# A change to a kernel

A Trainium2 kernel in Tile. Each change is traced through the code before it is run; then its result is given, and at the end why.

## The inputs

The reference program's inputs, by name, type and shape:

~~~text
L0_attn_x: float32 [4, 1024, 256]
L0_attn_W_xproj: float32 [130, 256]
L0_attn_dt_bias: float32 [2]
L0_attn_A_log: float32 [2]
L0_attn_D: float32 [2]
L0_ffn_w1: float32 [256, 1024]
L0_ffn_b1: float32 [1024]
L0_ffn_w2: float32 [1024, 256]
L0_ffn_b2: float32 [256]
L1_attn_Wqkv: float32 [256, 768]
L1_attn_bqkv: float32 [768]
L1_attn_Wout: float32 [256, 256]
L1_attn_bout: float32 [256]
L1_attn_omega: float32 [2, 16, 16, 32]
L1_attn_quad_nodes: float32 [2]
L1_attn_quad_weights: float32 [2]
L1_ffn_router_w: float32 [8, 256]
L1_ffn_expert_bias: float32 [8]
L1_ffn_w1: float32 [8, 512, 256]
L1_ffn_w3: float32 [8, 512, 256]
L1_ffn_w2: float32 [8, 256, 512]
L1_ffn_sw1: float32 [2, 512, 256]
L1_ffn_sw3: float32 [2, 512, 256]
L1_ffn_sw2: float32 [2, 256, 512]
~~~

## The kernel

This version passes the check below. Parts that the changes do not touch are left out, as marked.

~~~python
from contextlib import ExitStack
from types import SimpleNamespace
import numpy as np
import concourse.bass as bass
import concourse.tile as tile
from concourse import mybir
from concourse._compat import with_exitstack
from concourse.masks import make_identity, make_lower_triangular, make_upper_triangular
F32 = mybir.dt.float32
I32 = mybir.dt.int32
AF = mybir.ActivationFunctionType
ALU = mybir.AluOpType
AX = mybir.AxisListType
NO_SYNC = mybir.DependencyInfo(mybir.DependencyClass.NoSync, mybir.DependencyReason.DATA)
P = 128
NB, T, D = 4, 1024, 256
TB = 512
NT = TB // P
NBLK = NB * T // TB
KC = D // P
NST, NH1 = 64, 2
HID0 = 1024
NH, HD, NF = 16, 16, 64
VW = 32
NE, NSH, HID = 8, 2, 512
NTOK = NB * T
NSLOT = (2 * NTOK + NE * (P - 1)) // P
LN_EPS = 1e-5
CLIP_LO = float(np.exp(-20.0))
_VEC = {}
# ... lines 31 to 36 left out
NVEC = _at
NVEC0 = _VEC["bqkv"].start
def _later(name):
    return slice(_VEC[name].start - NVEC0, _VEC[name].stop - NVEC0)
NCOL = HID0 // P + 2
PSUM_BANKS = (2, 2, 4)
@with_exitstack
def two_layers(ctx: ExitStack, tc: tile.TileContext, x, vecs, cols, wx, w1, w2, wqkv, wout, om, rw, moe, out):
    nc = tc.nc
    const = ctx.enter_context(tc.tile_pool(name="const", bufs=1))
    dram = ctx.enter_context(tc.tile_pool(name="dram", bufs=1, space=bass.MemoryType.DRAM))
    xp = ctx.enter_context(tc.tile_pool(name="xp", bufs=1))
    sm = ctx.enter_context(tc.tile_pool(name="sm", bufs=2))
    psum = [
        ctx.enter_context(tc.tile_pool(name=f"psum{n}", bufs=bufs, space=bass.MemoryType.PSUM))
        for n, bufs in enumerate(PSUM_BANKS)
    ]
    def bank(name, n):
        return psum[n].tile([P, 512], F32, tag="bank", name=name)
    xv = x.rearrange("b (n c p) d -> (b n) p c d", c=NT, p=P)
    xs = [xp.tile([P, NT, D], F32, tag=f"x{i}", name=f"x{i}") for i in range(NBLK)]
    l0_pool = tc.tile_pool(name="l0", bufs=1, side="right")
    wk0 = l0_pool.__enter__()
    wx_sb = wk0.tile([P, KC, 2 + 2 * NST], F32, name="wx_sb")
    vec0 = wk0.tile([P, NVEC0], F32, name="vec0")
    w1_sb = wk0.tile([P, KC, HID0], F32, name="w1_sb")
    w2_sb = wk0.tile([P, HID0 // P, D], F32, name="w2_sb")
    att_pool = tc.tile_pool(name="att", bufs=1)
    wka = att_pool.__enter__()
    wqkv_sb = wka.tile([P, KC, 3 * D], F32, name="wqkv_sb")
    wout_sb = wka.tile([P, KC, D], F32, name="wout_sb")
    om_sb = wka.tile([P, 2, P], F32, name="om_sb")
    vec = const.tile([P, NVEC - NVEC0], F32, name="vec")
    col = const.tile([P, NCOL], F32, name="col")
    rw_sb = const.tile([P, KC, NE], F32, name="rw_sb")
# ... lines 72 to 81 left out
    nc.sync.dma_start(out=wout_sb, in_=wout)
    nc.sync.dma_start(out=rw_sb, in_=rw)
    for i in range(2, NBLK):
        nc.sync.dma_start(out=xs[i], in_=xv[i])
    ident = const.tile([P, P], F32, name="ident")
    make_identity(nc, ident)
    mask_le = const.tile([P, P], F32, name="mask_le")
    make_upper_triangular(nc, mask_le)
    mask_gt = const.tile([P, P], F32, name="mask_gt")
    make_lower_triangular(nc, mask_gt, diag=False)
    ones = const.tile([P, P], F32, name="ones")
    nc.gpsimd.memset(ones, 1.0)
    mask_lt = const.tile([P, P], F32, name="mask_lt")
    make_upper_triangular(nc, mask_lt, diag=False)
    rev = const.tile([P, NE], F32, name="rev")
    for e in range(NE):
        nc.gpsimd.memset(rev[:, e : e + 1], float(NE - e))
    xg = dram.tile([NSLOT * P, D], F32, name="xg")
    yg = dram.tile([NSLOT * P, D], F32, name="yg")
    hot = const.tile([P, 2, NTOK // P, NE], F32, name="hot")
    wgt = const.tile([P, 2, NTOK // P], F32, name="wgt")
    ahead = const.tile([P, NTOK // P + 1, NE], F32, name="ahead")
    nc.gpsimd.memset(ahead[:, 0, :], 0.0)
    slot = const.tile([P, 2, NTOK // P], mybir.dt.int32, name="slot")
    whose = const.tile([1, NSLOT], mybir.dt.int32, name="whose")
    neg_a = const.tile([P, NH1], F32, name="neg_a")
    nc.scalar.activation(neg_a, vec0[:, _VEC["A_log"]], AF.Exp)
    nc.vector.tensor_scalar_mul(neg_a, neg_a, -1.0)
    d_plus = const.tile([P, NH1], F32, name="d_plus")
    nc.vector.tensor_scalar_add(d_plus, vec0[:, _VEC["D"]], 1.0)
    def rsqrt(v, shape, tag):
        r = sm.tile(shape, F32, tag=f"{tag}_r", name=f"{tag}_r")
        s = sm.tile(shape, F32, tag=f"{tag}_s", name=f"{tag}_s")
        nc.vector.tensor_single_scalar(s.bitcast(I32), v.bitcast(I32), 1, ALU.logical_shift_right)
        nc.vector.tensor_scalar(r.bitcast(I32), s.bitcast(I32), -1.0, float(0x5F3759DF), ALU.mult, ALU.add)
        for _ in range(3):
            nc.vector.scalar_tensor_tensor(s, r, -0.5, r, ALU.mult, ALU.mult)
            nc.vector.tensor_mul(s, s, v)
            nc.vector.scalar_tensor_tensor(r, s, 1.5, r, ALU.add, ALU.mult)
        return r
    def transposed(t, i, tiles, n, engines):
        width = len(tiles) * P
        engines = list(engines)
        for c0 in range(0, KC, 512 // width):
            chunks = range(c0, min(KC, c0 + 512 // width))
            ps = bank(f"ps_t{t.name}_{c0}", n)
            at = 0
            for c in chunks:
                for j in tiles:
                    nc.tensor.transpose(ps[:, at : at + P], xs[i][:, j, c * P : (c + 1) * P], ident)
                    at += P
            engines.pop(0)(t[:, c0 : chunks[-1] + 1, :].rearrange("p c t -> p (c t)"), ps[:, :at])
        return t
    def layernorm(i):
        st = sm.tile([P, NT, 6], F32, tag="ln_st", name=f"ln_st{i}")
        mv = sm.tile([P, NT, 2], F32, tag="ln_mv", name=f"ln_mv{i}")
        v = sm.tile([P, NT], F32, tag="ln_v", name=f"ln_v{i}")
        for j in range(NT):
            nc.vector.bn_stats(st[:, j, :], xs[i][:, j, :])
            nc.vector.bn_aggr(mv[:, j, :], st[:, j, :])
        nc.vector.tensor_scalar_add(v, mv[:, :, 1], LN_EPS)
        r = rsqrt(v, [P, NT], "ln")
        for j in range(NT):
            nc.vector.tensor_scalar(
                xs[i][:, j, :], xs[i][:, j, :], mv[:, j, 0:1], r[:, j : j + 1], ALU.subtract, ALU.mult
            )
    tasks = []
    class Task:
        def __init__(self, run, cost, rank, after=(), pool=None, banks=0, hold=1.5):
            self.run, self.cost, self.rank, self.after = run, cost, rank, [d for d in after if d[0] is not None]
            self.pool, self.banks, self.hold, self.end = pool, banks, hold, None
            tasks.append(self)
# ... lines 154 to 174 left out
    states = [None] * NB
    ssd_end, ffn_end, proj_end, tail_end = {}, {}, {}, {}
    def ssd_block(i, wk):
        x_i = xs[i]
        v = SimpleNamespace(am={}, bs={}, wt={}, y={})
        def small(tag):
            return sm.tile([P, NT, NH1], F32, tag=f"ssd_{tag}", name=f"ssd_{tag}{i}")
        def turn_x():
            v.xt = wk.tile([P, KC, TB], F32, tag="xt", name=f"xt{i}")
            transposed(v.xt, i, range(NT), 0, (nc.vector.tensor_copy, nc.scalar.copy))
            v.bcT = wk.tile([NST, 2, TB], F32, tag="bcT", name=f"bcT{i}", bufs=2)
        def project(s):
            ps = bank(f"ps_bc{i}_{s}", 0)
            for k in range(KC):
                nc.tensor.matmul(
                    ps[:NST, :],
                    wx_sb[:, k, NH1 + s * NST : NH1 + (s + 1) * NST],
                    v.xt[:, k, :],
                    start=(k == 0),
                    stop=(k == KC - 1),
                )
            nc.scalar.copy(v.bcT[:, s, :], ps[:NST, :])
        def steps():
            ps = bank(f"ps_dtb{i}", 0).rearrange("p (j n) -> p j n", j=NT)
# ... lines 199 to 207 left out
            dtb = v.dtb = wk.tile([P, NT, NH1 + NST], F32, tag="dtb", name=f"dtb{i}", bufs=2)
            nc.scalar.copy(dtb, ps[:, :, : NH1 + NST])
            z, e, w, w2, q, dt, a = v.chain = [small(t) for t in ("z", "e", "w", "w2", "q", "dt", "a")]
            bias = vec0[:, _VEC["dt_bias"]].unsqueeze(1).to_broadcast([P, NT, NH1])
# ... lines 212 to 219 left out
            for n in (15.0, 13.0, 11.0, 9.0, 7.0, 5.0, 3.0):
                nc.vector.scalar_tensor_tensor(q, q, 1.0 / n, w2, ALU.add, ALU.mult)
            nc.vector.scalar_tensor_tensor(q, q, 1.0, w, ALU.add, ALU.mult)
            nc.vector.tensor_scalar_max(z, z, 0.0)
            nc.vector.scalar_tensor_tensor(dt, q, 2.0, z, ALU.mult, ALU.add)
            nc.vector.tensor_mul(a, dt, neg_a.unsqueeze(1).to_broadcast([P, NT, NH1]))
        def sums():
            dt, a = v.chain[5:]
            ps = bank(f"ps_cum{i}", 0)
            af = a.rearrange("p j h -> p (j h)")
            n8 = NT * NH1
            for s, m in enumerate((mask_le, mask_gt, ones)):
                nc.tensor.matmul(ps[:, s * n8 : (s + 1) * n8], m, af, start=True, stop=True)
            ex = v.ex = sm.tile([P, 3, NT, NH1], F32, tag="ssd_ex", name=f"ssd_ex{i}")
            nc.scalar.activation(ex.rearrange("p s j h -> p (s j h)"), ps[:, : 3 * n8], AF.Exp)
            dts = v.dts = small("dts")
            nc.vector.tensor_mul(dts, dt, ex[:, 1])
            shade(0)
        def shade(j):
            v.am[j] = wk.tile([P, NH1, P], F32, tag="am", name=f"am{i}_{j}", bufs=2)
            v.bs[j] = wk.tile([P, NH1, NST], F32, tag="bs", name=f"bs{i}_{j}", bufs=2)
            for h in range(NH1):
                nc.gpsimd.tensor_scalar_mul(v.am[j][:, h, :], mask_gt, v.chain[6][:, j, h : h + 1])
            for h in range(NH1):
                nc.gpsimd.tensor_scalar_mul(v.bs[j][:, h, :], v.dtb[:, j, NH1:], v.dts[:, j, h : h + 1])
        def weights(j):
            tok = slice(j * P, (j + 1) * P)
# ... lines 247 to 250 left out
            sc = wk.tile([P, P], F32, tag="sc", name=f"sc{i}_{j}", bufs=2)
            dec = wk.tile([P, NH1, P], F32, tag="dec", name=f"dec{i}_{j}", bufs=2)
            nc.scalar.activation(dec.rearrange("p h l -> p (h l)"), ps[:, P : (1 + NH1) * P], AF.Exp)
            nc.vector.tensor_mul(sc, ps[:, :P], mask_le)
            v.wt[j] = wk.tile([P, NH1, P], F32, tag="wt", name=f"wt{i}_{j}", bufs=2)
# ... lines 256 to 261 left out
        def outputs(j):
            state = states[i // 2]
            tok = slice(j * P, (j + 1) * P)
            first = i % 2 == 0 and j == 0
            ps_y = bank(f"ps_y{i}_{j}", 0)
            for h in range(NH1):
                nc.tensor.matmul(
                    ps_y[:, h * P : (h + 1) * P],
                    v.wt[j][:, h, :],
                    x_i[:, j, h * P : (h + 1) * P],
                    start=True,
                    stop=True,
                )
            if not first:
                nc.tensor.matmul(
                    ps_y[:, D : 2 * D], v.bcT[:, 1, tok], state.rearrange("n h p -> n (h p)"), start=True, stop=True
                )
            v.y[j] = ps_y
        def advance(j):
            state = states[i // 2]
            first, last = i % 2 == 0 and j == 0, i % 2 == 1 and j == NT - 1
            if not last:
# ... lines 284 to 292 left out
                new = wk.tile([NST, NH1, P], F32, tag="state", name=f"state{i}_{j}", bufs=2)
                if first:
                    nc.vector.tensor_copy(new.rearrange("n h p -> n (h p)"), ps_s[:NST, :D])
                else:
                    for h in range(NH1):
                        nc.vector.scalar_tensor_tensor(
# ... lines 299 to 302 left out
                            ALU.mult,
                            ALU.add,
                        )
                states[i // 2] = new
            ps_y = v.y[j]
            for h in range(NH1):
                xh = x_i[:, j, h * P : (h + 1) * P]
                nc.vector.scalar_tensor_tensor(
                    xh, xh, d_plus[:, h : h + 1], ps_y[:, h * P : (h + 1) * P], ALU.mult, ALU.add
                )
                if not first:
                    nc.vector.scalar_tensor_tensor(
                        xh, ps_y[:, D + h * P : D + (h + 1) * P], v.ex[:, 0, j, h : h + 1], xh, ALU.mult, ALU.add
                    )
            if j == NT - 1:
                layernorm(i)
        r = i
        t_x = Task(turn_x, 0.9, r, [(ssd_end.get(i - 1), 0.0)], 0, 2)
        t_b = Task(lambda: project(0), 1.8, r + 0.1, [(t_x, 1.7)], 0, 1)
        t_c = Task(lambda: project(1), 1.8, r + 0.2, [(t_x, 1.7)], 0, 1)
        t_d = Task(steps, 1.8, r + 0.05, [(t_x, 1.7)], 0, 1)
        t_u = Task(sums, 0.7, r + 0.3, [(t_d, 6.5)], 0, 1, 1.0)
        t_s = None
        for j in range(NT):
            s = r + 0.3 + 0.15 * j
            t_w = Task(lambda j=j: weights(j), 0.7, s, [(t_c, 1.5), (t_b, 1.5), (t_u, 4.0), (t_s, 0.0)], 0, 1, 2.0)
            t_y = Task(lambda j=j: outputs(j), 0.9, s + 0.1, [(t_w, 2.8), (t_s, 1.5), (ssd_end.get(i - 1), 1.5)], 0, 1, 2.5)
            t_s = Task(lambda j=j: advance(j), 0.5, s + 0.1, [(t_y, 0.0)], 0, 1, 1.5)
        ssd_end[i] = t_s
    def ffn_block(i, wk):
        v = SimpleNamespace(ps=None)
        def turn_x():
            v.xT = wk.tile([P, KC, TB], F32, tag="xT", name=f"xT{i}")
            transposed(v.xT, i, range(NT), 1, (nc.vector.tensor_copy, nc.scalar.copy))
            v.hT = wk.tile([P, HID0 // P, TB], F32, tag="hT", name=f"hT{i}")
        def hidden(ms):
            for m in ms:
                ps = bank(f"ps_h{i}_{m}", 1)
                for k in range(KC):
                    nc.tensor.matmul(
                        ps, w1_sb[:, k, m * P : (m + 1) * P], v.xT[:, k, :], start=(k == 0), stop=(k == KC - 1)
                    )
                nc.scalar.activation(v.hT[:, m, :], ps, AF.Gelu, bias=col[:, m : m + 1])
        def outputs(j):
            if j == 0:
                b2 = vec0[:, _VEC["b2"]].unsqueeze(1).to_broadcast([P, NT, D])
                nc.gpsimd.tensor_add(xs[i], xs[i], b2)
            if j % 2 == 0:
                v.ps = bank(f"ps_f{i}_{j}", 1).rearrange("p (s d) -> p s d", s=2)
            for m in range(HID0 // P):
                nc.tensor.matmul(
                    v.ps[:, j % 2, :],
                    v.hT[:, m, j * P : (j + 1) * P],
                    w2_sb[:, m, :],
                    start=(m == 0),
                    stop=(m == HID0 // P - 1),
                )
            if j % 2 == 1:
                nc.vector.tensor_add(xs[i][:, j - 1 : j + 1, :], v.ps, xs[i][:, j - 1 : j + 1, :])
            if j == NT - 1:
                layernorm(i)
        r = i + 1.4
        last = Task(turn_x, 0.9, r, [(ssd_end[i], 10.0), (ffn_end.get(i - 1), 0.0)], 1, 2)
        wait = 1.7
        for n in range(2):
            last = Task(lambda n=n: hidden(range(4 * n, 4 * n + 4)), 7.0, r + 0.25 * n, [(last, wait)], 1, 2, 1.0)
            wait = 0.0
        wait = 1.2
        for j in range(NT):
            last = Task(lambda j=j: outputs(j), 3.5, r + 0.5 + 0.12 * j, [(last, wait)], 1, (j + 1) % 2, 1.5)
            wait = 0.0
        ffn_end[i] = last
    front, used_end, feat_end, at_tile = {}, {}, {}, {}
    TH = TB // 2
    NJ = NT // 2
    def attn_front(hb, wk):
        i, j0 = hb // 2, hb % 2 * NJ
        v = SimpleNamespace()
        bq = vec[:, _later("bqkv")]
        def turn_x():
            v.xT = wk.tile([P, KC, TH], F32, tag="xTa", name=f"xTa{hb}", bufs=2)
            transposed(v.xT, i, range(j0, j0 + NJ), 2, (nc.scalar.copy,))
            v.qk = wk.tile([P, NJ, 2 * D], F32, tag="qk", name=f"qk{hb}", bufs=2)
            v.sq = wk.tile([P, NJ, 2 * D], F32, tag="qkT", name=f"sq{hb}", bufs=1)
            v.v1 = wk.tile([P, NJ, NH, VW], F32, tag="v1", name=f"v1{hb}", bufs=2)
            nc.gpsimd.memset(v.v1[:, :, :, HD:], 0.0)
            nc.gpsimd.memset(v.v1[:, :, :, HD : HD + 1], 1.0)
        def project(j):
            ps = bank(f"ps_qk{hb}_{j}", 2)
            for k in range(KC):
                nc.tensor.matmul(
                    ps, v.xT[:, k, j * P : (j + 1) * P], wqkv_sb[:, k, : 2 * D], start=(k == 0), stop=(k == KC - 1)
                )
            nc.vector.tensor_add(v.qk[:, j, :], ps, bq[:, : 2 * D])
            nc.gpsimd.tensor_mul(v.sq[:, j, :], v.qk[:, j, :], v.qk[:, j, :])
            if j < NJ - 1:
                return
            ss = sm.tile([P, NJ * 2 * NH], F32, tag="ss", name=f"ss{hb}")
            nc.vector.tensor_reduce(ss, v.sq.rearrange("p j (h e) -> p (j h) e", e=HD), AX.X, ALU.add)
            nc.vector.tensor_scalar_max(ss, ss, 1e-24)
            rn = rsqrt(ss, [P, NJ * 2 * NH], "qkn").rearrange("p (j h) -> p j h", j=NJ)
            for j in range(NJ):
                qkh = v.qk[:, j, :].rearrange("p (h e) -> p h e", e=HD)
                nc.gpsimd.tensor_mul(qkh, qkh, rn[:, j, :].unsqueeze(2).to_broadcast([P, 2 * NH, HD]))
        def values():
            ps = bank(f"ps_v{hb}", 2).rearrange("p (j d) -> p j d", j=NJ)
            for j in range(NJ):
                for k in range(KC):
                    nc.tensor.matmul(
                        ps[:, j, :],
                        v.xT[:, k, j * P : (j + 1) * P],
                        wqkv_sb[:, k, 2 * D :],
                        start=(k == 0),
                        stop=(k == KC - 1),
                    )
            for j in range(NJ):
                nc.vector.tensor_add(
                    v.v1[:, j, :, :HD],
                    ps[:, j, :].rearrange("p (h e) -> p h e", e=HD),
                    bq[:, 2 * D :].rearrange("p (h e) -> p h e", e=HD),
                )
        def turn_qk(s):
            if s == 1:
                v.qkT = wk.tile([P, 4, TH], F32, tag="qkT", name=f"qkT{hb}", bufs=1)
            ps = bank(f"ps_qkT{hb}_{s}", 2)
            for q in range(2):
                for j in range(NJ):
                    at = (q * NJ + j) * P
                    c = 2 * s + q
                    nc.tensor.transpose(ps[:, at : at + P], v.qk[:, j, c * P : (c + 1) * P], ident)
            nc.scalar.copy(v.qkT[:, 2 * s : 2 * s + 2, :].rearrange("p c t -> p (c t)"), ps)
        def features(s):
            ft = wk.tile([P, 4, 2, TH], F32, tag="qkf", name=f"{'qk'[s]}f{hb}", bufs=4)
            front.setdefault(hb, {})[s] = ft
            front[hb]["v"] = v.v1
            ps = [bank(f"ps_p{hb}_{s}{r}", 2) for r in range(4)]
            for q in range(2):
                for r in range(4):
                    rows = slice(r * 2 * HD, (r + 1) * 2 * HD)
                    nc.tensor.matmul(
                        ps[r][:, q * TH : (q + 1) * TH],
                        om_sb[rows, q, :],
                        v.qkT[rows, 2 * s + q, :],
                        start=True,
                        stop=True,
                    )
            for r in range(4):
                f = ft[:, r].rearrange("p q t -> p (q t)")
                if r % 2 == 0:
                    nc.vector.tensor_scalar(f, ps[r], fcap, ffloor, ALU.min, ALU.max)
                    nc.scalar.activation(f, f, AF.Exp, bias=fbias)
                    if s == 0:
                        nc.gpsimd.tensor_scalar_mul(f, f, csq)
                else:
                    nc.scalar.activation(f, ps[r], AF.Relu, bias=fcap, scale=-1.0)
                    nc.scalar.activation(f, f, AF.Exp, bias=twenty, scale=-1.0)
                    if s == 0:
                        nc.gpsimd.tensor_scalar(f, f, CLIP_LO, csq, ALU.max, ALU.mult)
                    else:
                        nc.vector.tensor_scalar_max(f, f, CLIP_LO)
        r = hb / 2 + 2.0
        used = used_end.get(hb - 2)
        t_x = Task(turn_x, 0.45, r, [(ffn_end[i], 10.0), (used, 0.0), (constants, 0.0)], 2, 1)
        t_q = Task(lambda: project(0), 1.8, r, [(t_x, 1.3)], 2, 1)
        t_q = Task(lambda: project(1), 1.8, r, [(t_q, 0.0), (feat_end.get(hb - 1), 0.0)], 2, 1)
        t_v = Task(values, 1.8, r + 0.1, [(t_x, 1.3)], 2, 1)
        t_k = Task(lambda: turn_qk(1), 0.45, r + 0.2, [(t_q, 9.0)], 2, 1)
        t_q = Task(lambda: turn_qk(0), 0.45, r + 0.2, [(t_k, 0.0)], 2, 1)
        t_k = Task(lambda: features(1), 0.95, r + 0.3, [(t_k, 1.5), (used, 0.0)], 2, 4, 2.5)
        feat_end[hb] = Task(lambda: features(0), 0.95, r + 0.3, [(t_q, 1.5), (t_k, 0.0), (t_v, 0.0)], 2, 4, 2.5)
    def attn_back(hb, wk):
        i, j0 = hb // 2, hb % 2 * NJ
        sc, kt, o, oT = {}, {}, {}, {}
        def scores(j):
            qf, kf = front[hb][0], front[hb][1]
            if j == 0:
                bout = vec[:, _later("bout")].unsqueeze(1).to_broadcast([P, NJ, D])
                nc.gpsimd.tensor_add(xs[i][:, j0 : j0 + NJ, :], xs[i][:, j0 : j0 + NJ, :], bout)
            tok = slice(j * P, (j + 1) * P)
            sc[j] = []
            for q in range(2):
                ps = [bank(f"ps_sc{hb}_{j}_{q}{s}", 2) for s in range(2)]
                for r in range(4):
                    for s in range(2):
                        rows = slice(s * NF, (s + 1) * NF)
                        nc.tensor.matmul(
                            ps[s][:, r * P : (r + 1) * P], kf[rows, r, q, tok], qf[rows, r, q, tok], start=True, stop=True
                        )
                t = wk.tile([P, 8, P], F32, tag="sc", name=f"sc{hb}_{j}_{q}", bufs=2)
                mask = mask_le.unsqueeze(1).to_broadcast([P, 4, P])
                for s in range(2):
                    t_s = t[:, 4 * s : 4 * s + 4, :]
                    ps_s = ps[s].rearrange("p (r t) -> p r t", t=P)
                    if (q, s) == (0, 0):
                        nc.scalar.copy(t_s, ps_s)
                        nc.gpsimd.tensor_mul(t_s, t_s, mask)
                    else:
                        nc.vector.tensor_mul(t_s, ps_s, mask)
                sc[j].append(t)
        def turn_keys(j):
            kf = front[hb][1]
            tok = slice(j * P, (j + 1) * P)
            kt[j] = wk.tile([P, 2, 4 * P], F32, tag="kt", name=f"kt{hb}_{j}", bufs=1)
            for q in range(2):
                ps = bank(f"ps_k{hb}_{j}_{q}", 2)
                for r in range(4):
                    nc.tensor.transpose(ps[:, r * P : (r + 1) * P], kf[:, r, q, tok], ident)
                nc.scalar.copy(kt[j][:, q, :], ps)
        def outputs(j):
            qf, v1 = front[hb][0], front[hb]["v"]
            tok = slice(j * P, (j + 1) * P)
            first = hb % 4 == 0 and j == 0
            ps_o = bank(f"ps_o{hb}_{j}", 2)
            for g in range(4):
                for own in ((True,) if first else (False, True)):
                    for c in range(4):
                        h = 4 * g + c
                        f, s = h // 2, h % 2
                        nc.tensor.matmul(
                            ps_o[c * VW : (c + 1) * VW, g * P : (g + 1) * P],
                            v1[:, j, h, :] if own else kv[:, h, :],
                            sc[j][f // 4][:, 4 * s + f % 4, :] if own else qf[:, f % 4, f // 4, tok],
                            start=first or not own,
                            stop=own,
                        )
            o[j] = wk.tile([P, 4 * P], F32, tag="oraw", name=f"oraw{hb}_{j}", bufs=2)
            nc.scalar.copy(o[j], ps_o)
        def advance(j):
            v1 = front[hb]["v"]
            ps_v = bank(f"ps_s{hb}_{j}", 2)
            for q in range(2):
                for s in range(2):
                    for r in range(4):
                        nc.tensor.matmul(
                            ps_v[r * VW : (r + 1) * VW, (2 * q + s) * NF : (2 * q + s + 1) * NF],
                            v1[:, j, 8 * q + 2 * r + s, :],
                            kt[j][:, q, r * P + s * NF : r * P + (s + 1) * NF],
                            start=True,
# ... lines 541 to 546 left out
        def turn_state(j):
            ps_kv = bank(f"ps_kv{hb}_{j}", 2)
            for q in range(2):
                nc.tensor.transpose(ps_kv[:, q * P : (q + 1) * P], state[:, q * 2 * NF : (q + 1) * 2 * NF], ident)
            for s in range(2):
                rows = slice(s * NF, (s + 1) * NF)
                nc.scalar.copy(
                    kv[rows].rearrange("p (f s) e -> p f s e", s=2)[:, :, s, :],
                    ps_kv[rows, : 2 * P].rearrange("p (f e) -> p f e", e=VW),
                )
        def turn(j):
            ps = bank(f"ps_to{hb}_{j}", 2)
            for g in range(4):
                nc.tensor.transpose(ps[:, g * P : (g + 1) * P], o[j][:, g * P : (g + 1) * P], ident)
            oh = ps.rearrange("p (h e) -> p h e", e=VW)
            den = sm.tile([P, NH], F32, tag="den", name=f"den{hb}_{j}")
            nc.vector.tensor_scalar_max(den.unsqueeze(2), oh[:, :, HD : HD + 1], 1e-6)
            nc.vector.reciprocal(den, den)
            o[j] = wk.tile([P, D], F32, tag="o", name=f"o{hb}_{j}", bufs=2)
            nc.vector.tensor_mul(
                o[j].rearrange("p (h e) -> p h e", e=HD), oh[:, :, :HD], den.unsqueeze(2).to_broadcast([P, NH, HD])
            )
        def turn_back(j):
            ps = bank(f"ps_oT{hb}_{j}", 2)
            for c in range(KC):
                nc.tensor.transpose(ps[:, c * P : (c + 1) * P], o[j][:, c * P : (c + 1) * P], ident)
            oT[j] = wk.tile([P, KC, P], F32, tag="oT", name=f"oT{hb}_{j}", bufs=2)
            nc.scalar.copy(oT[j].rearrange("p c t -> p (c t)"), ps[:, :D])
        def project(j):
            ps = bank(f"ps_w{hb}_{j}", 2)
            for c in range(KC):
                nc.tensor.matmul(ps[:, :D], oT[j][:, c, :], wout_sb[:, c, :], start=(c == 0), stop=(c == KC - 1))
            x_j = xs[i][:, j0 + j, :]
            nc.vector.tensor_add(x_j, ps[:, :D], x_j)
            if hb % 2 == 1 and j == NJ - 1:
                layernorm(i)
        for j in range(NJ):
            n = NJ * hb + j
            r = hb / 2 + 2.4 + 0.25 * j
            before = at_tile.get(n - 1, {})
            far = at_tile.get(n - 2, {})
            last = hb % 4 == 3 and j == NJ - 1
            t_c = Task(lambda j=j: scores(j), 1.8, r, [(feat_end[hb], 7.0), (before.get("o"), 0.0)], 2, 4, 2.0)
            t_k = Task(lambda j=j: turn_keys(j), 0.9, r + 0.01, [(feat_end[hb], 3.0), (before.get("s"), 0.0)], 2, 2)
            t_o = Task(
                lambda j=j: outputs(j), 2.0, r + 0.02, [(t_c, 3.5), (before.get("kv"), 1.5), (far.get("to"), 0.0)], 2, 1, 1.2
            )
            at_tile[n] = dict(o=t_o)
            if not last:
                t_s = at_tile[n]["s"] = Task(lambda j=j: advance(j), 0.5, r + 0.03, [(t_k, 1.8), (before.get("kv"), 0.0)], 2, 1)
                at_tile[n]["kv"] = Task(lambda j=j: turn_state(j), 0.25, r - 0.1, [(t_s, 1.5), (t_o, 0.0)], 2, 1)
            t_t = at_tile[n]["to"] = Task(lambda j=j: turn(j), 0.45, r + 0.04, [(t_o, 1.3), (far.get("oT"), 0.0)], 2, 1, 1.8)
            t_t = at_tile[n]["oT"] = Task(lambda j=j: turn_back(j), 0.25, r, [(t_t, 2.2), (far.get("w"), 0.0)], 2, 1)
            t_w = at_tile[n]["w"] = Task(lambda j=j: project(j), 0.9, r, [(t_t, 1.3)], 2, 1)
        used_end[hb], proj_end[hb] = t_o, t_w
    def attn_tail(i, wk):
        v = SimpleNamespace()
        def turn_x():
            v.xT = wk.tile([P, KC, TB], F32, tag="xTr", name=f"xTr{i}")
            transposed(v.xT, i, range(NT), 2, (nc.scalar.copy, nc.scalar.copy))
        r = i + 3.6
        t_x = Task(turn_x, 0.9, r, [(proj_end[2 * i + 1], 10.0), (tail_end.get(i - 1), 0.0)], 2, 2)
        tail_end[i] = Task(lambda: router(i, v.xT), 1.8, r, [(t_x, 2.0)], 2, 1)
    def router(i, xT):
        shape = [P, NT, NE]
        at = slice(i * NT, (i + 1) * NT)
        def small(tag, width=NE):
            return sm.tile([P, NT, width], F32, tag=f"rt_{tag}", name=f"rt_{tag}{i}")
        ps = bank(f"ps_r{i}", 2)[:, : NT * NE].rearrange("p (j e) -> p j e", e=NE)
        for j in range(NT):
            for k in range(KC):
                nc.tensor.matmul(
                    ps[:, j, :], xT[:, k, j * P : (j + 1) * P], rw_sb[:, k, :], start=(k == 0), stop=(k == KC - 1)
                )
        lg = small("lg")
        nc.vector.tensor_add(lg, ps, vec[:, _later("rb")].unsqueeze(1).to_broadcast(shape))
        revb = rev.unsqueeze(1).to_broadcast(shape)
        tops = []
        for n in range(2):
            m, eq, pos = small(f"m{n}", 1), small(f"eq{n}"), small(f"pos{n}", 1)
            nc.vector.tensor_reduce(m, lg, AX.X, ALU.max)
            nc.vector.tensor_tensor(eq, lg, m.to_broadcast(shape), ALU.is_equal)
            nc.vector.tensor_mul(eq, eq, revb)
            nc.vector.tensor_reduce(pos, eq, AX.X, ALU.max)
            nc.vector.tensor_tensor(hot[:, n, at, :], eq, pos.to_broadcast(shape), ALU.is_equal)
            if n == 0:
                nc.vector.scalar_tensor_tensor(lg, hot[:, 0, at, :], -3.0e38, lg, ALU.mult, ALU.add)
            tops.append(m)
        e, r = small("e", 1), small("r", 1)
        nc.vector.tensor_sub(e, tops[1], tops[0])
        nc.scalar.activation(e, e, AF.Exp)
        nc.vector.tensor_scalar_add(r, e, 1.0)
        nc.vector.reciprocal(wgt[:, 0, at].unsqueeze(2), r)
        nc.vector.tensor_mul(wgt[:, 1, at].unsqueeze(2), e, wgt[:, 0, at].unsqueeze(2))
        sel = small("sel")
        nc.vector.tensor_add(sel, hot[:, 0, at, :], hot[:, 1, at, :])
        for j in range(NT):
            t = i * NT + j
            nc.vector.tensor_add(ahead[:, t + 1, :], ahead[:, t, :], sel[:, j, :])
    def dispatch(wk):
        step128 = wk.tile([P, NTOK // P], F32, name="step128")
        nc.gpsimd.iota(
            step128, [[P, NTOK // P]], base=0, channel_multiplier=0, allow_small_or_imprecise_dtypes=True
        )
        tile_no = wk.tile([1, NSLOT], F32, name="tile_no")
        nc.gpsimd.iota(tile_no, [[1, NSLOT]], base=0, channel_multiplier=0, allow_small_or_imprecise_dtypes=True)
        shape = [P, NTOK // P, NE]
        sel = wk.tile(shape, F32, name="sel")
# ... lines 655 to 658 left out
        ps = bank("ps_n", 2)[:, :NE]
        nc.tensor.matmul(ps, ones, ahead[:, NTOK // P, :], start=True, stop=True)
        n_e = sm.tile([P, NE], F32, name="n_e")
        nc.vector.tensor_copy(n_e, ps)
        full = wk.tile([P, NE, NTOK // P], F32, name="full")
# ... lines 664 to 667 left out
        run = [sm.tile([P, 2 * NE], F32, name=f"run{n}") for n in range(2)]
        for r in run:
            nc.vector.memset(r, 0.0)
        nc.vector.tensor_reduce(run[0][:, NE + 1 :], full[:, : NE - 1, :], AX.X, ALU.add)
        for s, n in enumerate((1, 2, 4)):
            a, b = run[s % 2], run[(s + 1) % 2]
            nc.vector.tensor_add(b[:, NE:], a[:, NE:], a[:, NE - n : 2 * NE - n])
        first = run[1][:, NE:]
        after = wk.tile([1, NSLOT, NE - 1], F32, name="after")
        nc.vector.tensor_tensor(
            after,
            tile_no.unsqueeze(2).to_broadcast([1, NSLOT, NE - 1]),
            first[:1, 1:].unsqueeze(1).to_broadcast([1, NSLOT, NE - 1]),
            ALU.is_ge,
        )
        own = wk.tile([1, NSLOT], F32, name="own")
        nc.vector.tensor_reduce(own, after, AX.X, ALU.add)
        nc.vector.tensor_copy(whose, own)
        base = sm.tile([P, NE], F32, name="base")
        nc.vector.tensor_scalar_mul(base, first, float(P))
        at = wk.tile(shape, F32, name="at")
        nc.vector.tensor_add(at, place.rearrange("p (t e) -> p t e", e=NE), base.unsqueeze(1).to_broadcast(shape))
        for n in range(2):
            mine = wk.tile(shape, F32, tag="mine", name=f"mine{n}", bufs=2)
            nc.vector.tensor_mul(mine, hot[:, n], at)
            sf = wk.tile([P, NTOK // P], F32, tag="sf", name=f"sf{n}", bufs=2)
            nc.vector.tensor_reduce(sf, mine, AX.X, ALU.add)
            nc.vector.tensor_copy(slot[:, n, :], sf)
        for i in range(NBLK):
            for j in range(NT):
                for n in range(2):
                    t = i * NT + j
                    ins = nc.gpsimd.indirect_dma_start(
                        out=xg,
                        out_offset=bass.IndirectOffsetOnAxis(ap=slot[:, n, t : t + 1], axis=0),
# ... lines 703 to 707 left out
    def shared_jobs(blocks, wk, w, n_bank, into=None):
        def hidden(i, n, xT):
            gT = wk.tile([P, HID // P, TB], F32, tag="gT", name=f"gT{n}_{i}", bufs=2)
            for m in range(HID // P):
                ps = [bank(f"ps_g{n}_{i}_{m}_{s}", n_bank[s]) for s in range(2)]
                for s in range(2):
                    for k in range(KC):
                        nc.tensor.matmul(
                            ps[s],
                            w[n][:, 2 * s + k, m * P : (m + 1) * P],
                            xT[:, k, :],
                            start=(k == 0),
                            stop=(k == KC - 1),
                        )
                sl = wk.tile([P, TB], F32, tag="sl", name=f"sl{n}_{i}_{m}", bufs=2)
# ... lines 723 to 748 left out
        for i in blocks:
            xT = wk.tile([P, KC, TB], F32, tag="xTs", name=f"xTs{i}")
            transposed(xT, i, range(NT), n_bank[0], (nc.scalar.copy, nc.vector.tensor_copy))
            yield 1.0
            for n in range(NSH):
                gT = yield from hidden(i, n, xT)
                if due:
                    yield from output(*due)
                due = i, n, gT
        yield from output(*due)
    def slot_tiles(w13, w2, wk):
        xeT, ge, geT, of = {}, {}, {}, {}
        def turn(s):
            xe = wk.tile([P, D], F32, tag="xe", name=f"xe{s}", bufs=4)
            nc.sync.dma_start(out=xe, in_=xg[s * P : (s + 1) * P, :])
            ps = bank(f"ps_xe{s}", 0)
            for c in range(KC):
                nc.tensor.transpose(ps[:, c * P : (c + 1) * P], xe[:, c * P : (c + 1) * P], ident)
            xeT[s] = wk.tile([P, KC, P], F32, tag="xeT", name=f"xeT{s}", bufs=2)
            nc.scalar.copy(xeT[s].rearrange("p c t -> p (c t)"), ps[:, :D])
        def hidden(s):
            e = of[s] = nc.tensor.value_load(whose[:1, s : s + 1], min_val=0, max_val=NE - 1)
# ... lines 771 to 780 left out
            se = wk.tile([P, HID], F32, tag="se", name=f"se{s}", bufs=2)
            nc.scalar.activation(se, pg[0], AF.Silu)
            ge[s] = wk.tile([P, HID], F32, tag="ge", name=f"ge{s}", bufs=2)
            nc.vector.tensor_mul(ge[s], se, pg[1])
        def turn_hidden(s):
            ps = bank(f"ps_gT{s}", 1)
            for m in range(HID // P):
                nc.tensor.transpose(ps[:, m * P : (m + 1) * P], ge[s][:, m * P : (m + 1) * P], ident)
            geT[s] = wk.tile([P, HID // P, P], F32, tag="geT", name=f"geT{s}", bufs=2)
            nc.vector.tensor_copy(geT[s].rearrange("p m t -> p (m t)"), ps)
        def output(s):
# ... lines 792 to 800 left out
            ye = wk.tile([P, D], F32, tag="ye", name=f"ye{s}", bufs=2)
            nc.scalar.copy(ye, ps[:, :D])
            nc.sync.dma_start(out=yg[s * P : (s + 1) * P, :], in_=ye)
        turn(0)
        for s in range(NSLOT):
            hidden(s)
            if s > 0:
                output(s - 1)
            if s < NSLOT - 1:
                turn(s + 1)
            turn_hidden(s)
        output(NSLOT - 1)
    def combine_block(i, wk):
        for j in range(NT):
            t = i * NT + j
            for n in range(2):
                y = wk.tile([P, D], F32, tag="y", name=f"y{t}_{n}", bufs=8)
                nc.gpsimd.indirect_dma_start(
                    out=y,
                    out_offset=None,
# ... lines 821 to 823 left out
                x_j = xs[i][:, j, :]
                nc.vector.scalar_tensor_tensor(x_j, y, wgt[:, n, t : t + 1], x_j, ALU.mult, ALU.add)
        layernorm(i)
        nc.sync.dma_start(out=out.rearrange("b (n c p) d -> (b n) p c d", c=NT, p=P)[i], in_=xs[i])
    node, weight = col[:, NCOL - 2 : NCOL - 1], col[:, NCOL - 1 : NCOL]
    fcap = const.tile([P, 1], F32, name="fcap")
    ffloor = const.tile([P, 1], F32, name="ffloor")
    fbias = const.tile([P, 1], F32, name="fbias")
    csq = const.tile([P, 1], F32, name="csq")
    twenty = const.tile([P, 1], F32, name="twenty")
    nc.gpsimd.memset(twenty, 20.0)
    kv = wka.tile([P, NH, VW], F32, name="kv")
    nc.gpsimd.memset(kv, 0.0)
    state = wka.tile([P, 4 * NF], F32, name="state")
    def attn_constants():
        v, s, r = (sm.tile([P, P], F32, tag=f"nd_{t}", name=f"nd_{t}", bufs=1) for t in "vsr")
        nc.vector.tensor_scalar(v, vec[:, _later("node")], 0.0, 2.0, ALU.max, ALU.mult)
        nc.scalar.activation(s, v, AF.Sqrt)
        nc.vector.tensor_scalar_max(r, s, 1e-30)
        nc.vector.reciprocal(r, r)
        nc.vector.tensor_mul(r, r, v)
        nc.vector.tensor_add(s, s, r)
        nc.vector.tensor_scalar_mul(s, s, 0.5)
        nc.vector.tensor_mul(om_sb, om_sb, s.unsqueeze(1).to_broadcast([P, 2, P]))
        nc.vector.tensor_scalar_add(fcap, node, 20.0)
        nc.vector.tensor_scalar_add(ffloor, node, -20.0)
        nc.vector.tensor_scalar_mul(fbias, node, -1.0)
        nc.vector.tensor_scalar(csq, weight, 0.0, 1.0 / 32.0, ALU.max, ALU.mult)
    def fill_slots(wk):
        zero = wk.tile([P, 1024], F32, name="zero")
        nc.gpsimd.memset(zero, 0.0)
        rows = xg.rearrange("(p n) d -> p (n d)", p=P)
        for c in range(0, NSLOT * D, 1024):
            n = min(1024, NSLOT * D - c)
            tc.keep_in_program_order(nc.scalar.dma_start(out=rows[:, c : c + n], in_=zero[:, :n]))
    early, sent = [0], [1, 2, 3]
    with tc.manual_schedule(engines={mybir.EngineType.PE}):
        for i in range(NBLK):
            ssd_block(i, wk0)
            ffn_block(i, wk0)
        constants = Task(attn_constants, 0.0, 1.0, [(ssd_end[0], 0.0)])
        Task(lambda: fill_slots(wk0), 0.0, 2.0, [(ffn_end[0], 0.0)])
        for hb in range(2 * NBLK):
            attn_front(hb, wka)
            attn_back(hb, wka)
            if hb % 2 == 1:
                attn_tail(hb // 2, wka)
        second = SimpleNamespace()
        def open_second():
            l0_pool.__exit__(None, None, None)
            second.ww = tc.tile_pool(name="l1w", bufs=1, side="right")
            ww = second.ww.__enter__()
            second.w = [ww.tile([P, 6, HID], F32, tag="w", name=f"w{n}", bufs=NSH) for n in range(NSH)]
            for n in range(NSH):
                nc.sync.dma_start(out=second.w[n], in_=moe[n])
            second.own = tc.tile_pool(name="l1o", bufs=1, side="right")
            own = second.own.__enter__()
            second.own_x = {i: own.tile([P, NT, D], F32, tag=f"own{i}", name=f"own{i}") for i in early}
            second.ws = tc.tile_pool(name="l1s", bufs=1, side="right")
            ws = second.wk = second.ws.__enter__()
            second.jobs = shared_jobs(early, ws, second.w, (0, 1), second.own_x)
        last = Task(open_second, 0.0, 0.0, [(ffn_end[NBLK - 1], 0.0)])
        wait = 20.0
        for k in range(1 + len(early) * NSH * 6):
            last = Task(lambda: next(second.jobs), 3.5, 100.0, [(last, wait)])
            wait = 0.0
        trace_tasks()
        for _ in second.jobs:
# ... lines 892 to 894 left out
        wr_pool = tc.tile_pool(name="l1r", bufs=1)
        wr = wr_pool.__enter__()
        w13 = wr.tile([P, NE * 4 * HID], F32, name="w13")
        w2e = wr.tile([P, NE * 2 * HID], F32, name="w2e")
# ... lines 899 to 909 left out
        for i in early:
            nc.gpsimd.tensor_add(xs[i], xs[i], own_x[i])
        for _ in shared_jobs(sent, ws, w, (0, 1)):
            pass
        second.ws.__exit__(None, None, None)
        second.own.__exit__(None, None, None)
        with tc.tile_pool(name="l1e", bufs=1, side="right") as ws:
            slot_tiles(w13, w2e, ws)
        with tc.tile_pool(name="l1c", bufs=1, side="right") as ws:
# ... lines 919 to 924 left out
def _rows(w):
    w = np.asarray(w)
    return w.reshape(-1, P, w.shape[-1]).transpose(1, 0, 2)
def _layout(g):
    omega = g["L1_attn_omega"]
    om = np.zeros((P, 2, P), omega.dtype)
    for h in range(NH):
        r0, c0 = (h % 8) * HD, (h % 2) * NF
        om[r0 : r0 + HD, h // 8, c0 : c0 + NF] = omega[:, h].transpose(1, 0, 2).reshape(HD, NF)
    nodes, weights = (np.tile(np.repeat(g[f"L1_attn_quad_{k}"], 32), 2)[:, None] for k in ("nodes", "weights"))
    def expert(w1, w3, w2):
        return np.concatenate([_rows(w1.T), _rows(w3.T), _rows(w2.T).reshape(P, 2, HID)], axis=1)
# ... lines 937 to 958 left out
def kernel(**inputs):
# ... lines 960 to 963 left out
    args = [
        nc.dram_tensor(f"in_{k}", a.shape, mybir.dt.from_np(a.dtype), kind="ExternalInput").ap()
        for k, a in arrays.items()
    ]
    out = nc.dram_tensor("out", (NB, T, D), F32, kind="ExternalOutput").ap()
# ... lines 969 to 973 left out
~~~

## The check

Each version is built for the chip and then run in the instruction-level simulator with its race detector on. The run must end, and the outputs must be finite and agree with the reference within bounds. A version can fail by a data race, a semaphore race, a deadlock, NaN or inf, wrong values, a read of memory that it has not written, or a refusal by the build. The simulator fills memory that was never written with NaN and refuses most reads of bytes that still belong to an earlier tile. Tile gives a tile its slot at its first write; tiles of one tag take their slots in the order in which the code first writes them, while other ready work may be reordered; a deadlock over slots is found when the kernel is built.

## Change 1, to the kernel above

~~~diff
--- before.py
+++ after.py
@@ -380,11 +380,11 @@
         v = SimpleNamespace()
         bq = vec[:, _later("bqkv")]
         def turn_x():
-            v.xT = wk.tile([P, KC, TH], F32, tag="xTa", name=f"xTa{hb}", bufs=2)
+            v.xT = wk.tile([P, KC, TH], F32, tag="xTa", name=f"xTa{hb}", bufs=3)
             transposed(v.xT, i, range(j0, j0 + NJ), 2, (nc.scalar.copy,))
             v.qk = wk.tile([P, NJ, 2 * D], F32, tag="qk", name=f"qk{hb}", bufs=2)
             v.sq = wk.tile([P, NJ, 2 * D], F32, tag="qkT", name=f"sq{hb}", bufs=1)
-            v.v1 = wk.tile([P, NJ, NH, VW], F32, tag="v1", name=f"v1{hb}", bufs=2)
+            v.v1 = wk.tile([P, NJ, NH, VW], F32, tag="v1", name=f"v1{hb}", bufs=3)
             nc.gpsimd.memset(v.v1[:, :, :, HD:], 0.0)
             nc.gpsimd.memset(v.v1[:, :, :, HD : HD + 1], 1.0)
         def project(j):
@@ -460,9 +460,9 @@
                         nc.gpsimd.tensor_scalar(f, f, CLIP_LO, csq, ALU.max, ALU.mult)
                     else:
                         nc.vector.tensor_scalar_max(f, f, CLIP_LO)
-        r = hb / 2 + 2.0
+        r = hb / 2 + 1.3
         used = used_end.get(hb - 2)
-        t_x = Task(turn_x, 0.45, r, [(ffn_end[i], 10.0), (used, 0.0), (constants, 0.0)], 2, 1)
+        t_x = Task(turn_x, 0.45, r, [(ffn_end[i], 10.0), (used_end.get(hb - 3), 0.0), (constants, 0.0)], 2, 1)
         t_q = Task(lambda: project(0), 1.8, r, [(t_x, 1.3)], 2, 1)
         t_q = Task(lambda: project(1), 1.8, r, [(t_q, 0.0), (feat_end.get(hb - 1), 0.0)], 2, 1)
         t_v = Task(values, 1.8, r + 0.1, [(t_x, 1.3)], 2, 1)
@@ -582,7 +582,7 @@
                 layernorm(i)
         for j in range(NJ):
             n = NJ * hb + j
-            r = hb / 2 + 2.4 + 0.25 * j
+            r = hb / 2 + 1.7 + 0.25 * j
             before = at_tile.get(n - 1, {})
             far = at_tile.get(n - 2, {})
             last = hb % 4 == 3 and j == NJ - 1
@@ -602,9 +602,10 @@
     def attn_tail(i, wk):
         v = SimpleNamespace()
         def turn_x():
-            v.xT = wk.tile([P, KC, TB], F32, tag="xTr", name=f"xTr{i}")
-            transposed(v.xT, i, range(NT), 2, (nc.scalar.copy, nc.scalar.copy))
-        r = i + 3.6
+            v.xT = [wk.tile([P, KC, TH], F32, tag="xTa", name=f"xTr{i}_{n}", bufs=3) for n in range(2)]
+            for n in range(2):
+                transposed(v.xT[n], i, range(n * NJ, (n + 1) * NJ), 2, (nc.scalar.copy,))
+        r = i + 2.9
         t_x = Task(turn_x, 0.9, r, [(proj_end[2 * i + 1], 10.0), (tail_end.get(i - 1), 0.0)], 2, 2)
         tail_end[i] = Task(lambda: router(i, v.xT), 1.8, r, [(t_x, 2.0)], 2, 1)
     def router(i, xT):
@@ -616,7 +617,11 @@
         for j in range(NT):
             for k in range(KC):
                 nc.tensor.matmul(
-                    ps[:, j, :], xT[:, k, j * P : (j + 1) * P], rw_sb[:, k, :], start=(k == 0), stop=(k == KC - 1)
+                    ps[:, j, :],
+                    xT[j // NJ][:, k, j % NJ * P : (j % NJ + 1) * P],
+                    rw_sb[:, k, :],
+                    start=(k == 0),
+                    stop=(k == KC - 1),
                 )
         lg = small("lg")
         nc.vector.tensor_add(lg, ps, vec[:, _later("rb")].unsqueeze(1).to_broadcast(shape))
@@ -850,11 +855,11 @@
         nc.vector.tensor_scalar_mul(fbias, node, -1.0)
         nc.vector.tensor_scalar(csq, weight, 0.0, 1.0 / 32.0, ALU.max, ALU.mult)
     def fill_slots(wk):
-        zero = wk.tile([P, 1024], F32, name="zero")
+        zero = wk.tile([P, 512], F32, name="zero")
         nc.gpsimd.memset(zero, 0.0)
         rows = xg.rearrange("(p n) d -> p (n d)", p=P)
-        for c in range(0, NSLOT * D, 1024):
-            n = min(1024, NSLOT * D - c)
+        for c in range(0, NSLOT * D, 512):
+            n = min(512, NSLOT * D - c)
             tc.keep_in_program_order(nc.scalar.dma_start(out=rows[:, c : c + n], in_=zero[:, :n]))
     early, sent = [0], [1, 2, 3]
     with tc.manual_schedule(engines={mybir.EngineType.PE}):
~~~

### Trace

1. The diff in order.
   - `attn_front.turn_x`: tag `xTa` goes from 2 to 3 slots and tag `v1` from 2 to 3. Tag `qkT` (`sq` and `qkT`) stays at `bufs=1`.
   - Front rank: `r = hb / 2 + 1.3` instead of 2.0. `t_x` waits for `used_end.get(hb - 3)` instead of `hb - 2`.
   - Back rank: 1.7 instead of 2.4.
   - `attn_tail.turn_x`: two `[P, KC, TH]` tiles in tag `xTa` replace one `xTr` tile. The rank drops to `i + 2.9`.
   - `router`: the operand becomes `xT[j // NJ][:, k, j % NJ * P : ...]`.
   - `fill_slots`: `zero` is 512 wide, and the loop steps by 512.

2. `fill_slots` by hand. NSLOT = (8192 + 1016) // 128 = 71, and 71 * 256 = 18176 columns. The starts are 0, 512, ..., 17920. The first and middle trips have n = 512, and the last has n = 256. Source and destination widths agree, and 36 DMAs cover every column once. `zero` is filled by the memset in front of them. This is sound.

3. Tail shapes. For n = 0, `transposed` gets tiles 0 and 1, so width is 256 and `512 // width` is 2. The loop has one trip, c0 = 0, with chunks 0 and 1. Four transposes fill columns 0 to 511 of one bank, and one `nc.scalar.copy` moves 512 values into a tile of 2 * 256. For n = 1 the tiles are 2 and 3, with a fresh one-entry engine tuple. Two banks are used in all, as the task declares. ScalarE may read PSUM by the Trainium skill's PSUM page.

4. Router indices. j = 0 reads tile 0, columns 0:128; j = 1 reads tile 0, 128:256; j = 2 reads tile 1, 0:128; j = 3 reads tile 1, 128:256. The layout is [chunk, token], so k selects the feature chunk. The caller passes `v.xT`, now a list, when the task runs. Each read has a writer.

5. Space. An `xTa` tile is 2 * 256 * 4 = 2048 bytes, and a `v1` tile is 2 * 16 * 32 * 4 = 4096 bytes. Pool `att` gains 2048 + 4096 and loses `xTr`, 4096, for +2048. Pool `l0` loses 2048 through `zero`. While both pools are open the sum is unchanged. Once `l0` is closed, `att` is 2 KiB larger beside `l1w`, `l1o` and `l1s`. That total cannot be formed because of omitted lines, but the growth is small.

6. Do three `v1` slots match the wait on `hb - 3`? Front 3 reuses the slot of front 0. Its reader `outputs(1)` is `used_end[0]`, but `advance(1)` of back 0 also reads `v1` and is outside that wait. The memset on GpSimd then waits for the slot, and Tile supplies the semaphore. It is a wait, not a race, and PE can still reach `advance` unless it runs out of banks.

7. Can `xTa` run short with the tail in it? Tail 0 needs two slots and waits only for `proj_end[1]` and the previous tail. Fronts 2, 3 and even 4 (after `used_end[1]`) may have turned by then. If front 3 and one more of them still owe `project(1)` when `router` is traced, the tail's copy would wait on PE work behind `router`. No printed dependency excludes this. Whether it occurs depends on `trace_tasks`, which is left out.

8. The single slot of tag `qkT` needs the same question. `project(0)` of front hb makes the first write of `sq{hb}`: `nc.gpsimd.tensor_mul(v.sq[:, j, :], ...)`. `sq{hb}` is last read by the reduce in `project(1)`. `turn_qk(1)` then first writes `qkT{hb}`, which is read until `features(0)`, that is `feat_end[hb]`. A working order is sq0, qkT0, sq1, qkT1.

9. What holds sq1 behind qkT0? `project(0)` of front 1 waits only for its own `t_x` plus 1.3. The wait on `feat_end.get(hb - 1)` sits on `project(1)`. `t_x` of front 1 waits for `ffn_end[0]` and `constants`, as `used_end` has nothing for it in either version. So for front 1 only ranks and estimated times keep the order.

10. Times and ranks, old. `turn_qk(1)` of front 0 waits 9.0 after `project(1)` of front 0. Within those 9.0, work ranked below front 1's 2.5 is ssd block 2 from 2.0 (`turn_x` 0.9 and three projections of 1.8) and ffn block 1 at 2.4 (0.9 and 7.0). That is over 14 of cost, enough to fill the window.

11. New. Front 0 has rank 1.3 and front 1 has 1.8. Ssd block 2 stays at 2.0 and ffn block 1 at 2.4, so both now rank behind front 1. Of the other chains only ssd block 1, up to 1.85, can compete, and it is largely older work. Front 0 runs `t_x`, `project(0)`, `project(1)` and `values` (rank 1.4). Then `project(0)` of front 1 is the lowest-ranked ready task inside the 9.0 gap, if `rank` orders as its name says.

12. The later fronts. Before, front 2 could turn only after `used_end[0]`, which follows `feat_end[0]` by 7.0 + 3.5 plus the second tile. `turn_qk` of front 1 is about 1.8 + 9.0 after `feat_end[0]`. That delay shielded the order. Now `t_x` of front 2 has no `used_end` wait, since `hb - 3` is -1, and that of front 3 has only the one on back 0. The shield is gone for them too.

13. Consequence of the order sq0, sq1, qkT0. sq1 takes the only slot after front 0's reduce. qkT0's copy on ScalarE waits until sq1 is released. sq1's release needs the reduce in `project(1)` of front 1, which needs that task's matmuls. That task waits for `feat_end[0]`, so on PE its matmuls stand behind the `features` matmuls of front 0, which read qkT0. PE waits for qkT0, qkT0 waits for sq1, and sq1 waits for PE. PE is under `manual_schedule`, so the matmuls do not pass each other, and the cycle is closed. It would be found at build.

14. Weighing. The shapes, indices and fill are sound, and no new access goes unordered, since Tile supplies the waits. The first likely fault is the slot cycle on tag `qkT`, with the `xTa` shortage of step 7 as a second one of the same kind. Both depend on the order from the omitted `trace_tasks`, which leaves real room for a pass. The forecast is a deadlock over slots.

Verdict before the run: it deadlocks (chance of passing: 38 in 100).

### Result

The version deadlocked.

~~~text
DeadlockException: Deadlock detected!
Tile v13_1635 (needed by I-1636, InstMemset from kernel.py::388) is waiting for a slot of tag 'v1' of pool 'att' (bufs=3); all of that tag's slots are held by v10_737, v11_749, v12_1623.
Tile qkT0_887 (needed by I-893, InstTensorCopy from kernel.py::433) is waiting for a slot of tag 'qkT' of pool 'att' (bufs=1); all of that tag's slots are held by sq1_748.
Tile am2_2_1299 (needed by I-1301, InstTensorScalarPtr from kernel.py::242) is waiting for a slot of tag 'am' of pool 'l0' (bufs=2); all of that tag's slots are held by am2_0_978, am2_1_1039.
If the tiles on a line above must be live at the same time, raise bufs= for their tag or give some of them another tag.
  line 974, in kernel: with tile.TileContext(nc) as tc:
~~~

## Trying a fix

Steps 9 and 13 found it: `sq1_748` holds the one `qkT` slot that `qkT0_887` needs at line 433. The `v13_1635` and `am2_2_1299` lines likely follow. Waiting for `feat_end[hb - 1]` at `t_x`, rather than at `project(0)`, also bounds step 7's `xTa` demand.

~~~diff
--- before.py
+++ after.py
@@ -463,7 +463,8 @@
         r = hb / 2 + 1.3
         used = used_end.get(hb - 2)
-        t_x = Task(turn_x, 0.45, r, [(ffn_end[i], 10.0), (used_end.get(hb - 3), 0.0), (constants, 0.0)], 2, 1)
+        ready = [(ffn_end[i], 10.0), (used_end.get(hb - 3), 0.0), (feat_end.get(hb - 1), 0.0), (constants, 0.0)]
+        t_x = Task(turn_x, 0.45, r, ready, 2, 1)
         t_q = Task(lambda: project(0), 1.8, r, [(t_x, 1.3)], 2, 1)
-        t_q = Task(lambda: project(1), 1.8, r, [(t_q, 0.0), (feat_end.get(hb - 1), 0.0)], 2, 1)
+        t_q = Task(lambda: project(1), 1.8, r, [(t_q, 0.0)], 2, 1)
         t_v = Task(values, 1.8, r + 0.1, [(t_x, 1.3)], 2, 1)
         t_k = Task(lambda: turn_qk(1), 0.45, r + 0.2, [(t_q, 9.0)], 2, 1)
~~~

`sq{hb}` can now be written only after `features(0)` of the previous front is traced, so the order is sq0, qkT0, sq1, qkT1. One front at most still owes reads of `xTa`; with two tail tiles that makes three, the slot count. No tile grows. The left-out `trace_tasks` may still expose a PSUM bank cycle or another slot order under the lower ranks, and the race detector has yet to see this schedule. A pass is more likely than not. Chance of passing: 77 in 100.

The patched version passed the check.

The pass confirms that with the new wait the build no longer meets the cycle and that the check finds no other fault; the patched version was not run on a chip. The patch cures the fault for the check, with more order than the `qkT` cycle needs: a wait at `project(0)` closes that one. It gives up placing the turn, `project(0)` and `values` of the next front ahead of the previous front's `features(0)`. That this wait was also needed for `xTa` is not proven.

## Why change 1 failed

The rule that decides it comes from the check's text: a tile takes its slot at its first write, and tiles of one tag are first written in code order. A slot is then held until its tile's last reader. In the passing kernel front 1 had the same waits. Its rank of 2.5 likely left other work to fill the 9.0 after `project(1)`; how `trace_tasks` weighs rank is not printed.

On a chip. The build stops while the instructions are being ordered, so no program exists and nothing reaches a chip.

The trace in hindsight. Steps 8 to 13 decided it, and step 13 gives the reported cycle. Steps 10 and 11 recount correctly (6.3 + 7.9 = 14.2; ranks 1.8 against 2.0 and 2.4), but leaned on the left-out `trace_tasks`; the message confirms their order, the squares of front 1 ahead of `qkT0`. Step 6 is false in "PE can still reach `advance` unless it runs out of banks": PE is stopped by tag `qkT`, and no bank is named. The `xTa` shortage of step 7 is absent from the message. The patched version keeps three `xTa` slots and the tail's use of them, but its wait at `t_x` leaves at most one front with reads of `xTa` still to be traced, so its pass does not show whether the shortage would have come up without that wait.

To carry over. When ranks or start waits of pipelined tasks change, check each tag whose slots the rounds share, above all a single-slot tag with two kinds of tile. Where the next round's first write can take a slot that this round still needs, and that slot's release waits behind this round's work on an engine with a fixed order, raise `bufs=` for the tag, give some of the tiles another tag, or put this round's tiles first by a stated dependency; ranks and estimated times only happen to keep that order.
